# Reordered start-up of the attention phase: weight folding, mask casts, zero points and gates moved into the first pair's step, with new PSUM homes for the start-up products

A Trainium2 kernel in raw Bass, reviewed for correctness before it was run.

## The reference

~~~python
import numpy as np
import jax
import jax.numpy as jnp
def _softmax(x, axis=-1):
    return jax.nn.softmax(x, axis=axis)
def _gelu(x):
    return jax.nn.gelu(x, approximate=True)
def _silu(x):
    return jax.nn.silu(x)
def _sigmoid(x):
    return jax.nn.sigmoid(x)
def _layernorm(x, axis=-1, eps=1e-05):
    m = jnp.mean(x, axis=axis, keepdims=True)
    v = jnp.var(x, axis=axis, keepdims=True)
    return (x - m) / jnp.sqrt(v + eps)
def _scatter_add(tgt, idx, src, axis=0):
    return tgt.at[idx].add(src)
def _segment_sum(src, seg, n):
    return jax.ops.segment_sum(src, seg, n)
kernel_name = 'mk_flamingo_gated_d1_seqx_r8_4bc8f0'
def setup_inputs(seed: int=0):
    np.random.seed(seed)
    _w = jnp.asarray
    def _rec_inputs():
        import jax
        import jax.numpy as jnp
        _rk = jax.random.key(seed)
        x = -0.0003929 + 0.9999 * jax.random.normal(jax.random.fold_in(_rk, 1), (32, 64, 512), jnp.float32)
        _lenS = 64 - jax.random.randint(jax.random.fold_in(_rk, 7), (32,), 0, max(1, 64 // 4) + 1, jnp.int32)
        _lenS2 = 64 - jax.random.randint(jax.random.fold_in(_rk, 8), (32,), 0, max(1, 64 // 4) + 1, jnp.int32)
        _ctx_4096P = jax.random.normal(jax.random.fold_in(_rk, 11), (32, 16, 512), jnp.float32)
        _ctx_4096c = jax.random.dirichlet(jax.random.fold_in(_rk, 511), 0.3 * jnp.ones((16,), jnp.float32), (32, 64))
        _ctx_4096t = jnp.einsum('bsk,bkd->bsd', _ctx_4096c, _ctx_4096P)
        _ctx_4096t = _ctx_4096t * jax.lax.rsqrt(jnp.mean(jnp.square(_ctx_4096t)) + 1e-12) * 0.953939
        ctx_4096 = 2.81802e-05 + 1.00001 * (_ctx_4096t + 0.3 * jax.random.normal(jax.random.fold_in(_rk, 611), (32, 64, 512), jnp.float32))
        _g = jax.random.normal(jax.random.fold_in(_rk, 9001), (2, 1), jnp.float32)
        _g = jnp.sign(_g) * jnp.maximum(jnp.abs(_g), 1.0) + (_g == 0) * 1.0
        g_xattn = _g[0]
        g_ffn = _g[1]
        return (x, ctx_4096, g_xattn, g_ffn)
    x, ctx_4096, g_xattn, g_ffn = _rec_inputs()
    def _L0_xattn_setup():
        import jax, jax.numpy as jnp
        import numpy as np
        DIM = 64
        HEADS = 8
        DIM_HEAD = 64
        HIDDEN = HEADS * DIM_HEAD
        SCALE = DIM_HEAD ** (-0.5)
        key = jax.random.key(seed)
        ks = jax.random.split(key, 9)
        b, n = (8, 512)
        std = 1.0 / np.sqrt(DIM)
        return {'q': jax.random.normal(ks[0], (b, DIM, n), jnp.float32), 'k': jax.random.normal(ks[1], (b, DIM, n), jnp.float32), 'v': jax.random.normal(ks[2], (b, DIM, n), jnp.float32), 'Wq': jax.random.normal(ks[3], (HIDDEN, DIM), jnp.float32) * std, 'Wk': jax.random.normal(ks[4], (HIDDEN, DIM), jnp.float32) * std, 'Wv': jax.random.normal(ks[5], (HIDDEN, DIM), jnp.float32) * std, 'Wo': jax.random.normal(ks[6], (DIM, HIDDEN), jnp.float32) * (1.0 / np.sqrt(HIDDEN)), 'bo': jax.random.normal(ks[7], (DIM,), jnp.float32) * 0.01, 'g': jnp.ones((1, DIM, 1), jnp.float32)}
    _L0_xattn_all = _L0_xattn_setup()
    _L0_xattn_in = {k: v for k, v in _L0_xattn_all.items() if k in ('Wq', 'Wk', 'Wv', 'Wo', 'bo', 'g')}
    del _L0_xattn_all
    def _L0_ffn_setup():
        import jax, jax.numpy as jnp
        import numpy as np
        HIDDEN = 512
        INTER = 1376
        GROUPSIZE = 128
        PACK = 8
        def dequant_gptq(qweight, scales, zeros, groupsize):
            K = qweight.shape[0] * PACK
            N = qweight.shape[1]
            k = jnp.arange(K)
            q = qweight[k // PACK, :] >> (k % PACK * 4)[:, None] & 15
            n = jnp.arange(N)
            z = zeros[:, n // PACK] >> (n % PACK * 4)[None, :] & 15
            s = scales.astype(jnp.float32)
            zp = (z.astype(jnp.float32) + 1.0) * s
            g = k // groupsize
            return q.astype(jnp.float32) * s[g] - zp[g]
        key = jax.random.key(seed)
        ks = jax.random.split(key, 11)
        imax = 2147483647
        G_h = HIDDEN // GROUPSIZE
        G_i = (INTER + GROUPSIZE - 1) // GROUPSIZE
        x = (jax.random.normal(ks[0], (2, 256, HIDDEN), dtype=jnp.float32) * 0.5).astype(jnp.float16)
        return {'x': x, 'gate_qweight': jax.random.randint(ks[1], (HIDDEN // PACK, INTER), 0, imax, dtype=jnp.int32), 'gate_scales': (jax.random.uniform(ks[2], (G_h, INTER), dtype=jnp.float32) * 0.01 + 0.001).astype(jnp.float16), 'gate_zeros': jax.random.randint(ks[3], (G_h, INTER // PACK), 0, imax, dtype=jnp.int32), 'up_qweight': jax.random.randint(ks[4], (HIDDEN // PACK, INTER), 0, imax, dtype=jnp.int32), 'up_scales': (jax.random.uniform(ks[5], (G_h, INTER), dtype=jnp.float32) * 0.01 + 0.001).astype(jnp.float16), 'up_zeros': jax.random.randint(ks[6], (G_h, INTER // PACK), 0, imax, dtype=jnp.int32), 'down_qweight': jax.random.randint(ks[7], (INTER // PACK, HIDDEN), 0, imax, dtype=jnp.int32), 'down_scales': (jax.random.uniform(ks[8], (G_i, HIDDEN), dtype=jnp.float32) * 0.01 + 0.001).astype(jnp.float16), 'down_zeros': jax.random.randint(ks[9], (G_i, HIDDEN // PACK), 0, imax, dtype=jnp.int32)}
    _L0_ffn_all = _L0_ffn_setup()
    _L0_ffn_in = {k: v for k, v in _L0_ffn_all.items() if k in ('gate_qweight', 'gate_scales', 'gate_zeros', 'up_qweight', 'up_scales', 'up_zeros', 'down_qweight', 'down_scales', 'down_zeros')}
    del _L0_ffn_all
    return {'x': x, 'ctx_4096': ctx_4096, 'g_xattn': g_xattn, 'g_ffn': g_ffn, 'L0_xattn_Wq': _L0_xattn_in['Wq'], 'L0_xattn_Wk': _L0_xattn_in['Wk'], 'L0_xattn_Wv': _L0_xattn_in['Wv'], 'L0_xattn_Wo': _L0_xattn_in['Wo'], 'L0_xattn_bo': _L0_xattn_in['bo'], 'L0_xattn_g': _L0_xattn_in['g'], 'L0_ffn_gate_qweight': _L0_ffn_in['gate_qweight'], 'L0_ffn_gate_scales': _L0_ffn_in['gate_scales'], 'L0_ffn_gate_zeros': _L0_ffn_in['gate_zeros'], 'L0_ffn_up_qweight': _L0_ffn_in['up_qweight'], 'L0_ffn_up_scales': _L0_ffn_in['up_scales'], 'L0_ffn_up_zeros': _L0_ffn_in['up_zeros'], 'L0_ffn_down_qweight': _L0_ffn_in['down_qweight'], 'L0_ffn_down_scales': _L0_ffn_in['down_scales'], 'L0_ffn_down_zeros': _L0_ffn_in['down_zeros']}
def reference(x, ctx_4096, g_xattn, g_ffn, L0_xattn_Wq, L0_xattn_Wk, L0_xattn_Wv, L0_xattn_Wo, L0_xattn_bo, L0_xattn_g, L0_ffn_gate_qweight, L0_ffn_gate_scales, L0_ffn_gate_zeros, L0_ffn_up_qweight, L0_ffn_up_scales, L0_ffn_up_zeros, L0_ffn_down_qweight, L0_ffn_down_scales, L0_ffn_down_zeros):
    import jax
    import jax.numpy as jnp
    def _L0_xattn_ref(q, k, v, Wq, Wk, Wv, Wo, bo, g):
        import jax, jax.numpy as jnp
        import numpy as np
        DIM = 64
        HEADS = 8
        DIM_HEAD = 64
        HIDDEN = HEADS * DIM_HEAD
        SCALE = DIM_HEAD ** (-0.5)
        b = q.shape[0]
        qh = jnp.einsum('bcn,oc->bon', q, Wq).reshape(b, HEADS, DIM_HEAD, -1)
        kh = jnp.einsum('bcn,oc->bon', k, Wk).reshape(b, HEADS, DIM_HEAD, -1)
        vh = jnp.einsum('bcn,oc->bon', v, Wv).reshape(b, HEADS, DIM_HEAD, -1)
        qh = jax.nn.softmax(qh, axis=-2) * SCALE
        kh = jax.nn.softmax(kh, axis=-1)
        context = jnp.einsum('bhdn,bhen->bhde', kh, vh)
        out = jnp.einsum('bhde,bhdn->bhen', context, qh)
        out = out.reshape(b, HIDDEN, -1)
        out = jnp.einsum('bcn,oc->bon', out, Wo) + bo[None, :, None]
        norm = jnp.maximum(jnp.sqrt(jnp.sum(out * out, axis=1, keepdims=True)), 1e-12)
        return out / norm * g * np.sqrt(DIM)
    def _L0_ffn_ref(x, gate_qweight, gate_scales, gate_zeros, up_qweight, up_scales, up_zeros, down_qweight, down_scales, down_zeros):
        import jax, jax.numpy as jnp
        import numpy as np
        HIDDEN = 512
        INTER = 1376
        GROUPSIZE = 128
        PACK = 8
        def dequant_gptq(qweight, scales, zeros, groupsize):
            K = qweight.shape[0] * PACK
            N = qweight.shape[1]
            k = jnp.arange(K)
            q = qweight[k // PACK, :] >> (k % PACK * 4)[:, None] & 15
            n = jnp.arange(N)
            z = zeros[:, n // PACK] >> (n % PACK * 4)[None, :] & 15
            s = scales.astype(jnp.float32)
            zp = (z.astype(jnp.float32) + 1.0) * s
            g = k // groupsize
            return q.astype(jnp.float32) * s[g] - zp[g]
        B, S, H = x.shape
        x2 = x.reshape(-1, H).astype(jnp.float32)
        Wg = dequant_gptq(gate_qweight, gate_scales, gate_zeros, GROUPSIZE)
        Wu = dequant_gptq(up_qweight, up_scales, up_zeros, GROUPSIZE)
        Wd = dequant_gptq(down_qweight, down_scales, down_zeros, GROUPSIZE)
        gate = x2 @ Wg
        up = x2 @ Wu
        inter = gate * jax.nn.sigmoid(gate) * up
        out = (inter @ Wd).astype(jnp.float16)
        return out.reshape(B, S, H)
    x = x + jnp.tanh(g_xattn[0]) * _L0_xattn_ref(_layernorm(x, axis=-1), ctx_4096, ctx_4096, L0_xattn_Wq, L0_xattn_Wk, L0_xattn_Wv, L0_xattn_Wo, L0_xattn_bo, L0_xattn_g)
    x = x + jnp.tanh(g_ffn[0]) * _L0_ffn_ref(_layernorm(x, axis=-1), L0_ffn_gate_qweight, L0_ffn_gate_scales, L0_ffn_gate_zeros, L0_ffn_up_qweight, L0_ffn_up_scales, L0_ffn_up_zeros, L0_ffn_down_qweight, L0_ffn_down_scales, L0_ffn_down_zeros)
    return x
_drawn_inputs = setup_inputs
def setup_inputs(seed=0):
    import zlib
    import numpy as np
    out = dict(_drawn_inputs(seed))
    spreads = {'L0_xattn_g': (1.0, 0.2)}
    factors = {}
    for name, (base, spread) in spreads.items():
        noise = np.random.default_rng([zlib.crc32(name.encode()), seed]).standard_normal(out[name].shape)
        drawn = base * np.exp(spread * noise) if base else spread * noise
        out[name] = jnp.asarray(drawn.astype(out[name].dtype))
    for name, factor in factors.items():
        out[name] = (out[name] * factor).astype(out[name].dtype)
    return out
~~~

## The kernel before

This version passed the check below.

Parts that the change does not touch are left out, as marked.

~~~python
from contextlib import ExitStack
import concourse.bass as bass
from concourse import mybir
F32, F32R, BF16, F16, I32 = (mybir.dt.float32, mybir.dt.float32r, mybir.dt.bfloat16, mybir.dt.float16,
                             mybir.dt.int32)
ALU = mybir.AluOpType
ACT = mybir.ActivationFunctionType
AX = mybir.AxisListType
P = 128
BATCH, C, N = 32, 64, 512
HEADS, DH = 8, 64
O = HEADS * DH
OT = O // P
NT = N // P
PAIRS = BATCH // 2
EPS = 1e-5
INTER, GROUP, PACK = 1376, 128, 8
GH = N // GROUP
IT = (INTER + P - 1) // P
ROWS = BATCH * C
CHUNK = 512
CHUNKS = ROWS // CHUNK
TPC = CHUNK // P
XSCALE = 256.0
POOL_CONSTS = 25
DVE_CONSTS = 6
DOWNS = 4
assert IT == DOWNS * (PAIRS // 2 - 2 - GH) + 3
ZW = 16
ZROWS = GH * INTER // PACK // ZW
ZWD = 22
ZROWSD = IT * N // PACK // ZWD
# ... lines 33 to 53 left out
def attention(nc, x, ctx, g_xattn, wq, wk, wv, wo, bo, g, matrices, xall, stats2, ident, w_gu, d_int,
              ek, ekT, xT_hi, xT_lo, scale_T):
    with ExitStack() as st:
        def sb(name, shape, dt=F32):
            return st.enter_context(nc.sbuf_tensor(name, shape, dt))
        def sem(name):
            return st.enter_context(nc.semaphore(name))
# ... lines 61 to 115 left out
        zeros_plus = [nc.dram_tensor(f"zeros_plus{m}", shape, BF16, kind="Internal").ap()
# ... lines 117 to 119 left out
        s_rows16 = zero[0:2 * GH, 0:INTER].bitcast(F16)
        s_rows = packed[0:2 * GH, :].bitcast(F32)
        dve_pair, k_pair, act_pair = (st.enter_context(nc.psum_tensor(f"pair{i}", [P, 2, 512], F32)) for i in range(3))
        small = [st.enter_context(nc.psum_tensor(f"small{i}", [P, 512], F32)) for i in range(2)]
        k_pairs = [k_pair, act_pair]
        drain_ring = [k_pair[:, 0, :], k_pair[:, 1, :], act_pair[:, 0, :], act_pair[:, 1, :]]
        wq_ps, wk_ps, wo_ps = dve_pair[:, 0, :], dve_pair[:, 1, :], k_pair[:, 0, :]
        f_ps = [k_pair[:, 1, :], act_pair[:, 0, :]]
        wq_in, wk_in, wvo_in, small_in = (sem(n) for n in ("wq_in", "wk_in", "wvo_in", "small_in"))
        pool_consts, dve_consts = sem("pool_consts"), sem("dve_consts")
        weights_T, wT_ready, fold_mm, fold_ready = (sem(n) for n in ("weights_T", "wT_ready", "fold_mm", "fold_ready"))
        gate_parts = sem("gate_parts")
        wT_hi_ready, wT_lo_ready = sem("wT_hi_ready"), sem("wT_lo_ready")
        rden_step, norm_step, ss_bounded, bn2_done, yn_ready, rn_mm = (
            sem(n) for n in ("rden_step", "norm_step", "ss_bounded", "bn2_done", "yn_ready", "rn_mm"))
# ... lines 135 to 163 left out
        ctx_rows = ctx.rearrange("(p two) c n -> p (two c) n", two=2)
        def half(b):
            return slice(b * C, (b + 1) * C)
        def masks_made(eng):
            eng.wait_ge(pool_consts, POOL_CONSTS)
            eng.wait_ge(dve_consts, DVE_CONSTS)
        def load_weight_twice(eng, w, dst, done):
            for twice in range(2):
                eng.dma_start(dst[:, :, twice, :], w.rearrange("(t p) c -> p t c", p=P)).then_inc(done, 16)
        @block.sync
        def _(sp):
# ... lines 175 to 182 left out
            for b in range(2):
                sp.dma_start(bo_col[half(b), :], row(bo)).then_inc(small_in, 16)
                sp.dma_start(g_col[half(b), :], g.rearrange("one c two -> (one c) two")).then_inc(small_in, 16)
            sp.dma_start(tanh_col[:, :], row(g_xattn).to_broadcast([P, 1])).then_inc(small_in, 16)
            sp.wait_ge(dve_consts, 1)
            for m in range(2):
                sp.dma_start(zero_words[m * ZROWS:(m + 1) * ZROWS, 0:ZW],
                             matrices[m][2].rearrange("g w -> (g w)").rearrange("(r w) -> r w", w=ZW)
                             ).then_inc(zwords_in, 16)
            sp.dma_start(zero_words[2 * ZROWS:2 * ZROWS + ZROWSD, :],
                         matrices[2][2].rearrange("g w -> (g w)").rearrange("(r w) -> r w", w=ZWD)
                         ).then_inc(zwords_in, 16)
            sp.wait_ge(zplus_ready, 1)
            for m in range(2):
                sp.dma_start(zeros_plus[m].rearrange("g n -> (g n)").rearrange("(r n) -> r n", n=ZW * PACK),
                             zero_plus[m * ZROWS:(m + 1) * ZROWS, 0:ZW * PACK]).then_inc(zplus_out, 16)
            sp.dma_start(zeros_plus[2].rearrange("g n -> (g n)").rearrange("(r n) -> r n", n=ZWD * PACK),
                         zero_plus[2 * ZROWS:2 * ZROWS + ZROWSD, :]).then_inc(zplus_out, 16)
            def load_weights(p, kind, k, count):
                qweight = matrices[kind][0]
# ... lines 203 to 211 left out
                for c in range(count):
                    words = qweight[bass.ds((k + c) * (GROUP // PACK), rows // PACK), :]
                    sp.dma_start(packed[0:rows, c * cols:(c + 1) * cols],
                                 words.unsqueeze(1).to_broadcast([rows // PACK, PACK, cols])).then_inc(packed_in, 16)
            def step(p, par, project, combine, residual, following=None, more=True):
                if combine:
                    r = p - 1
# ... lines 219 to 224 left out
                    for b in range(2):
                        for part in range(2):
                            rows = b * C + part * HEADS
                            sp.dma_start(rden_rows[rows:rows + HEADS, :].bitcast(F32).rearrange("r (k m) -> r k m", m=C),
                                         rden_parts[half(b), part, :].bitcast(F32)).then_inc(rden_gathered, 16)
                if residual:
                    r2 = p - 2
# ... lines 232 to 265 left out
        def _(pool):
            made = [0]
            def then(ins):
                made[0] += 1
                ins.then_inc(pool_consts, 1)
                pool.wait_ge(pool_consts, made[0])
            def layernorm(p):
                pool.wait_ge(ln_stats, p + 1)
                moments(pool, stats[:, :], ln_work[:, :], inv_counts[:, :], half_eps[:, :], minus_half[:, 0:1], pool_step,
# ... lines 275 to 290 left out
                pool.wait_ge(x_hi, p + 1)
                pool.tensor_tensor(xs_lo[:, par, :], xn[:, :], xs_hi[:, par, :].bitcast(F32),
                                   ALU.subtract).then_inc(x_lo, 1)
            def step(p, par, residual, following=True):
                if following:
                    ctx_low(p + 1, 1 - par)
                    layernorm(p + 1)
                    x_low(p + 1, 1 - par)
                if residual:
                    inverse_norm(p - 2)
            then(pool.memset(ident[:, :], 0.0))
            then(pool.affine_select(out=ident[:, :], in_=ident[:, :], compare_op=ALU.not_equal, fill=1.0, base=0,
                                    pattern=[[-1, P]], channel_multiplier=1))
# ... lines 304 to 311 left out
            x_low(0, 0)
            then(pool.memset(head_of_row[:, :, :], 0.0))
            rows = head_of_row[:, :, :].rearrange("r t (e d) -> r t e d", e=2)
            for b in range(2):
                for part in range(2):
                    then(pool.affine_select(out=rows, in_=rows, compare_op=ALU.not_equal, fill=1.0,
                                            base=-(b * C + part * HEADS), pattern=[[-2, OT], [-1, 2], [0, DH]],
                                            channel_multiplier=1))
            then(pool.memset(batch_of_row[:, :], 0.0))
            rows = batch_of_row[:, :].rearrange("r (b c) -> r b c", b=2)
            for part in range(2):
                then(pool.affine_select(out=rows, in_=rows, compare_op=ALU.not_equal, fill=1.0, base=-2 * part,
                                        pattern=[[-1, 2], [0, C]], channel_multiplier=1))
            then(pool.iota(lane[:, :], [[0, 1]], base=0, channel_multiplier=4))
            then(pool.memset(head_sum[:, :, :], 0.0))
# ... lines 327 to 339 left out
            def second_moments(part):
# ... lines 341 to 346 left out
                pool.wait_ge(ln2_step, before + 8)
                pool.tensor_scalar(work[..., 6:7], work[..., 7:8], XSCALE, None, ALU.mult).then_inc(ln2_step, 1)
                pool.wait_ge(ln2_step, before + 9)
            second_moments(0)
# ... lines 351 to 359 left out
        def _(act):
# ... lines 361 to 363 left out
            def ctx_high(p, i, par):
                act.wait_ge(loaded[par], 32 * (i + 1))
                act.activation(cs_hi[:, par, :], ctx_raw[:, par, :], ACT.Copy).then_inc(c_hi, 1)
            def x_high(p, par):
                act.wait_ge(xn_ready, p + 1)
                act.activation(xs_hi[:, par, :], xn[:, :], ACT.Copy).then_inc(x_hi, 1)
            ctx_high(0, 0, 0)
            act.wait_ge(weights_T, 1)
            act.activation(wqT_hi[:, :], wq_ps, ACT.Copy).then_inc(wT_hi_ready, 1)
            act.wait_ge(weights_T, 2)
            act.activation(wkT_hi[:, :], wk_ps, ACT.Copy, scale=-1.0).then_inc(wT_hi_ready, 1)
            x_high(0, 0)
            act.wait_ge(weights_T, 3)
            act.activation(woT[:, :, :].rearrange("p t c -> p (t c)"), wo_ps[:, 0:OT * C], ACT.Copy).then_inc(wT_ready, 1)
            act.wait_ge(fold_mm, 1)
            act.wait_ge(dve_consts, DVE_CONSTS)
            for b in range(2):
                for e in range(2):
                    act.activation(foldT[half(b), b, e::2, :], f_ps[e][half(b), :].rearrange("c (h d) -> c h d", d=C)[:, e::2, :],
                                   ACT.Copy).then_inc(fold_ready, 1)
            act.wait_ge(pool_consts, POOL_CONSTS)
            act.activation(spread[:, :, :], head_of_row[:, :, :], ACT.Copy).then_inc(wT_ready, 1)
            act.activation(minus_spread[:, :, :], head_of_row[:, :, :], ACT.Copy, scale=-1.0).then_inc(wT_ready, 1)
            act.activation(spread_batch[:, :], batch_of_row[:, :], ACT.Copy).then_inc(wT_ready, 1)
            act.wait_ge(small_in, 16 * 5)
            act.activation(tanh_col[:, :], tanh_col[:, :], ACT.Tanh).then_inc(gate_parts, 1)
            def step(p, i, par, project, combine, residual, last=False, drain=False):
                r = p - 1
                first = isinstance(p, int) and p == 0
                def k_exp_tile(t, b):
                    act.wait_ge(k_max, 4 * p + t + 1)
                    if t == 0 and b == 0 and not first:
                        act.wait_ge(kt_mm, 4 * p)
                        act.wait_ge(kinv_ready, p)
                    act.activation(ek[:, b, t, :], k_pairs[t % 2][:, b, :], ACT.Exp, bias=kneg[:, b, t:t + 1],
                                   scale=-1.0, accum_out=ksum[:, k_slot(b, t):k_slot(b, t) + 1]).then_inc(k_exp, 1)
                def k_transposed(t):
                    act.wait_ge(kt_mm, 4 * p + t + 1)
                    act.activation(ekT[:, t, :, :], act_pair[:, :, :], ACT.Copy).then_inc(kt_evac, 1)
                def q_exp_tile(t):
                    act.wait_ge(q_mm, 4 * p + t + 1)
                    act.activation(eq[:, par, t, :, :], k_pair[:, :, :], ACT.Exp).then_inc(q_exp, 1)
                def denominators():
                    act.wait_ge(d_mm, r + 1)
                    act.activation(den[:, :], small[0][:, :], ACT.Copy).then_inc(d_evac, 1)
                def outputs():
                    act.wait_ge(f_mm, r)
                    act.activation(y0[:, :], small[1][:, :], ACT.Identity, bias=bo_col[:, 0:1]).then_inc(y_evac, 1)
                    act.activation(ysq[:, :], small[1][:, :], ACT.Square, bias=bo_col[:, 0:1]).then_inc(y_evac, 1)
                def context():
                    act.wait_ge(a_mm, r + 1)
                    act.activation(kctxT[:, :], small[0][:, :], ACT.Copy).then_inc(a_evac, 1)
                def squared_norms():
                    act.wait_ge(ss_mm, r)
                    act.activation(ss_rows[:, :], small[1][:, 0:P], ACT.Copy).then_inc(ss_evac, 1)
                if drain and combine:
                    outputs()
# ... lines 421 to 423 left out
                    act.wait_ge(scales_in, 32)
                    act.activation(s_rows, s_rows16, ACT.Copy, scale=1.0 / XSCALE).then_inc(s_cast, 1)
                    transposed(2, 3)
                    act.wait_ge(sT_mm, 1)
                    sT = drain_ring[3]
                    act.activation(scale_T[:, 0:IT - 1, :].rearrange("p i s -> p (i s)"), sT[:, 0:(IT - 1) * 8],
                                   ACT.Copy).then_inc(sT_ready, 1)
                    act.activation(scale_T[0:width(IT - 1), IT - 1, :], sT[0:width(IT - 1), (IT - 1) * 8:IT * 8],
                                   ACT.Copy).then_inc(sT_ready, 1)
                    transposed(3, 6)
                    squared_norms()
# ... lines 435 to 442 left out
                if not last:
                    ctx_high(p + 1, i + par, 1 - par)
                if combine:
                    denominators()
                k_exp_tile(0, 0)
                k_exp_tile(0, 1)
                if residual:
                    outputs()
                k_exp_tile(1, 0)
                k_exp_tile(1, 1)
                if not last:
                    x_high(p + 1, 1 - par)
                if residual:
                    squared_norms()
                k_exp_tile(2, 0)
                k_exp_tile(2, 1)
                if combine:
                    context()
                act.wait_ge(qmaxT_mm, p + 1)
                act.activation(qmax_rows[:, :], small[1][:, :], ACT.Copy).then_inc(qmaxT_evac, 1)
                k_exp_tile(3, 0)
                k_exp_tile(3, 1)
                for t in range(NT):
                    q_exp_tile(t)
                    k_transposed(t)
                    if t == 0:
                        act.wait_ge(ct_mm, p + 1)
                        act.activation(ctxT[:, :, :].rearrange("n t c -> n (t c)"), small[1][:, :],
                                       ACT.Copy).then_inc(ct_evac, 1)
            def transposed(first, end):
                for k in range(first, end):
                    act.wait_ge(xT_mm, k + 1)
                    act.activation(xT_hi[:, :, k * P:(k + 1) * P], drain_ring[k % 4].rearrange("k (g r) -> k g r", g=GH),
                                   ACT.Copy).then_inc(xT_hi_ready, 1)
            step(0, 0, 0, True, False, False)
            step(1, 0, 1, True, True, False)
# ... lines 479 to 488 left out
        def _(pe):
            pe.wait_ge(pool_consts, 2)
            pe.wait_ge(wq_in, 32)
            for t in range(OT):
# ... lines 493 to 495 left out
            for t in range(OT):
                last = pe.transpose(wk_ps[:, t * P:(t + 1) * P], wk_sb[:, t, :, :].rearrange("p a c -> p (a c)"), ident[:, :])
            last.then_inc(weights_T, 1)
            pe.wait_ge(wvo_in, 48)
            for t in range(OT):
                last = pe.transpose(wo_ps[:, t * C:(t + 1) * C], wo_sb[:, t * P:(t + 1) * P], ident[0:C, 0:C])
            last.then_inc(weights_T, 1)
            pe.wait_ge(wT_ready, 1)
            for h in range(HEADS):
                rows = half(h % 2)
                last = pe.matmul(f_ps[h % 2][:, h * C:(h + 1) * C], wv_sb[rows, h // 2, :, :].rearrange("p a c -> p (a c)"),
                                 woT[rows, h // 2, :], start=True, stop=True)
            last.then_inc(fold_mm, 1)
            pe.wait_ge(wT_lo_ready, 2)
            def step(p, i, par, project, combine, residual, drain=False):
                r = p - 1
                qpar = 1 - par
                def t_logits(t):
                    if not project:
                        return
                    if t == 0:
                        pe.wait_ge(x_hi, p + 1)
                        if residual:
                            pe.wait_ge(q_norm, 4 * r)
                        elif combine:
                            pe.wait_ge(t_max, 4 * p)
                    else:
                        pe.wait_ge(t_max, 4 * p + t)
                    for b in range(2):
                        last = pe.matmul(dve_pair[:, b, :], xs_hi[half(b), par, t * P:(t + 1) * P], wqT_hi[half(b), :],
                                         start=True, stop=True)
                    last.then_inc(t_mm, 1)
                def k_logits(t):
                    if not project:
                        return
                    if t == 0:
                        pe.wait_ge(c_lo, p + 1)
                        if combine:
                            pe.wait_ge(q_exp, 4 * p)
                        else:
                            pe.wait_ge(fold_ready, 4)
                    elif t == 1:
                        if combine:
                            pe.wait_ge(kt_evac, 4 * p)
                    else:
                        pe.wait_ge(k_exp, 8 * p + 2 * t - 2)
                    out, cols = k_pairs[t % 2], slice(t * P, (t + 1) * P)
                    for n, (w, c) in enumerate(((wkT_hi, cs_hi), (wkT_lo, cs_hi), (wkT_hi, cs_lo))):
                        for b in range(2):
                            last = pe.matmul(out[:, b, :], w[half(b), cols], c[half(b), par, :], start=(n == 0), stop=(n == 2))
                    last.then_inc(k_mm, 1)
                def output(t):
# ... lines 548 to 563 left out
                def denominators():
# ... lines 565 to 569 left out
                    if isinstance(p, int) and p == 1:
                        pe.wait_ge(pool_consts, POOL_CONSTS)
                    for tt in range(2):
                        for grp in range(4):
# ... lines 574 to 598 left out
                def q_max_rows():
                    if not project:
                        return
                    pe.wait_ge(t_max, 4 * p + 4)
                    if residual:
                        pe.wait_ge(ss_evac, r)
                    elif combine:
                        pe.wait_ge(ct_evac, r + 1)
                    for t in range(NT):
                        last = pe.transpose(small[1][:, t * P:(t + 1) * P],
                                            qmax[:, t, :, :].rearrange("n b h -> n (b h)"), ident[:, :])
                    last.then_inc(qmaxT_mm, 1)
                def fold_context():
                    if not combine:
                        return
                    pe.wait_ge(a_evac, r + 1)
# ... lines 615 to 636 left out
                def q_logits(t):
                    if not project:
                        return
                    if t == 0:
                        pe.wait_ge(k_exp, 8 * p + 6)
                        pe.wait_ge(x_lo, p + 1)
                        pe.wait_ge(qmaxT_evac, p + 1)
                        if not combine:
                            pe.wait_ge(wT_ready, 4)
                    else:
                        pe.wait_ge(q_exp, 4 * p + t)
                    cols = slice(t * P, (t + 1) * P)
                    for n, (w, v) in enumerate(((wqT_hi, xs_hi), (wqT_lo, xs_hi), (wqT_hi, xs_lo))):
                        for b in range(2):
                            pe.matmul(k_pair[:, b, :], w[half(b), cols], v[half(b), par, :], start=(n == 0), stop=False)
                    if t == 0:
                        pe.wait_ge(k_exp, 8 * p + 8)
# ... lines 654 to 657 left out
                def k_transposed(t):
                    if not project:
                        return
                    pe.wait_ge(pool_consts, 2)
                    if t > 0:
                        pe.wait_ge(kt_evac, 4 * p + t)
# ... lines 664 to 669 left out
                def ctx_transposed():
# ... lines 671 to 674 left out
                    for t in range(NT):
                        last = pe.transpose(small[1][:, t * P:(t + 1) * P], ctx_raw[:, par, t * P:(t + 1) * P], ident[:, :])
                    last.then_inc(ct_mm, 1)
                def spread_inverse_norm():
                    if not residual:
                        return
                    pe.wait_ge(rn_gathered, 32 * r)
                    if combine:
                        pe.wait_ge(m_evac, r + 1)
                    else:
                        pe.wait_ge(yn_ready, r - 1)
                    pe.matmul(small[0][:, :], spread_batch[0:C, :], rn_rows[0:C, :], start=True, stop=True).then_inc(rn_mm, 1)
                def ffn_input(*tiles):
                    for k in tiles:
# ... lines 689 to 731 left out
                        ffn_input(14)
                        spread_inverse_norm()
                        ffn_input(15)
                    return
                t_logits(0)
                k_logits(0)
                denominators()
                t_logits(1)
                k_logits(1)
                output(0)
                output(1)
                output(2)
                output(3)
# ... lines 745 to 781 left out
        def _(dve):
            def layernorm_stats(p, i, par):
# ... lines 784 to 786 left out
                dve.bn_stats(stats[:, :], xall[:, p, :]).then_inc(ln_stats, 1)
            def layernorm_apply(p):
                dve.wait_ge(rstd_ready, p + 1)
                if not (isinstance(p, int) and p == 0):
                    dve.wait_ge(x_lo, p)
                dve.tensor_scalar(xn[:, :], xall[:, p, :], ln_work[:, 0:1], ln_work[:, 7:8], ALU.subtract,
                                  ALU.mult).then_inc(xn_ready, 1)
            dve.memset(zero_words[:, :], 0).then_inc(dve_consts, 1)
            dve.memset(qmax[:, :, :, :], 0.0).then_inc(dve_consts, 1)
            layernorm_stats(0, 0, 0)
            dve.memset(foldT[:, :, :, :], 0.0).then_inc(dve_consts, 1)
            dve.memset(rden_rows[:, :].bitcast(F32), 0.0).then_inc(dve_consts, 1)
            dve.memset(rn_rows[:, :].bitcast(F32), 0.0).then_inc(dve_consts, 1)
            dve.memset(ss_sq[:, :], 0.0).then_inc(dve_consts, 1)
            layernorm_apply(0)
            for n, (ps, hi, lo, sign) in enumerate(((wq_ps, wqT_hi, wqT_lo, 1.0), (wk_ps, wkT_hi, wkT_lo, -1.0))):
                dve.wait_ge(wT_hi_ready, n + 1)
                dve.scalar_tensor_tensor(out=lo[:, :], in0=ps, scalar=sign, in1=hi[:, :].bitcast(F32), op0=ALU.mult,
                                         op1=ALU.subtract).then_inc(wT_lo_ready, 1)
            dve.wait_ge(zwords_in, 48)
            for e in range(PACK):
                last = dve.tensor_scalar(zero_ints[:, :, e], zero_words[:, :], 4 * e, 15, ALU.logical_shift_right,
                                         ALU.bitwise_and)
            last.then_inc(zints_ready, 1)
            dve.wait_ge(zints_ready, 1)
            dve.tensor_scalar(zero_plus[:, :], zero_ints[:, :, :].rearrange("p w e -> p (w e)"), 1.0, None,
                              ALU.add).then_inc(zplus_ready, 1)
            def gates():
                dve.wait_ge(gate_parts, 1)
                dve.tensor_scalar(gate_col[:, :], g_col[:, :], tanh_col[:, 0:1], float(C) ** 0.5, ALU.mult,
                                  ALU.mult).then_inc(gate_parts, 1)
                dve.wait_ge(gate_parts, 2)
                masks_made(dve)
                dve.tensor_scalar(nibble[:, :], lane[:, :], 31, None, ALU.bitwise_and).then_inc(nib, 1)
            def weight_rows(kind, k):
                return width(k) if kind == 2 and isinstance(k, int) else P
            def nibbles(p, kind, k, count):
                word = packed[0:weight_rows(kind, k), 0:count * matrices[kind][0].shape[1]]
                dve.wait_ge(packed_in, unpacked_in(p, kind))
                dve.tensor_scalar(word, word, nibble[0:weight_rows(kind, k), 0:1], 15, ALU.logical_shift_right,
                                  ALU.bitwise_and).then_inc(nib, 1)
            def less_zero(p, kind, k, count, part):
                rows, cols = weight_rows(kind, k), matrices[kind][0].shape[1]
# ... lines 830 to 839 left out
                if part == 0:
                    dve.wait_ge(zeros_in, 16 * (p - 1))
                    dve.wait_ge(nib, p)
                ins = dve.tensor_tensor(out, packed[0:rows, piece].unsqueeze(1), zero[0:rows, piece].unsqueeze(1), ALU.subtract)
                if done:
                    ins.then_inc(w_int, 1)
            def step(p, i, par, project, combine, residual, last=False, weights=None, drain=False):
                r, r2 = p - 1, p - 2
                def maxima(t):
                    dve.wait_ge(t_mm, 4 * p + t + 1)
                    dve.tensor_reduce(qmax[:, t, :, 0:HEADS], dve_pair[:, :, :].rearrange("n b (h d) -> n b h d", d=DH),
                                      AX.X, ALU.max).then_inc(t_max, 1)
                    dve.wait_ge(k_mm, 4 * p + t + 1)
                    dve.tensor_reduce(kneg[:, :, t], k_pairs[t % 2][:, :, :], AX.X, ALU.min).then_inc(k_max, 1)
                def normalise(t):
                    dve.wait_ge(b_mm, 4 * r + t + 1)
                    e = eq[:, 1 - par, t, :, :]
                    dve.tensor_tensor(e, e, dve_pair[:, :, :], ALU.mult).then_inc(q_norm, 1)
                def reciprocals():
                    dve.wait_ge(den_spread, 64 * (r + 1))
# ... lines 860 to 867 left out
                if project:
                    maxima(0)
                    if not last:
                        layernorm_stats(p + 1, i + par, 1 - par)
                    maxima(1)
                    if combine:
                        reciprocals()
                    if not last:
                        layernorm_apply(p + 1)
                    maxima(2)
                    maxima(3)
                if drain:
                    ffn_input(*((0, 4) if combine else (12, 14)))
                    if combine:
                        reciprocals()
                if isinstance(p, int) and p == 0:
                    gates()
                if drain and combine:
                    ffn_input(4, 8)
                if weights:
                    nibbles(p, *weights)
                if combine:
                    normalise(0)
                if residual:
                    dve.wait_ge(ss_spread, 32 * (r2 + 1))
                    dve.tensor_scalar(ss_max[:, :], ss_sq[:, :], 1e-24, None, ALU.max).then_inc(ss_bounded, 1)
                if combine:
                    dve.wait_ge(m_mm, r + 1)
# ... lines 896 to 909 left out
                    normalise(3)
                if drain:
                    ffn_input(*((10, 12) if combine else (14, 15)))
                if project:
                    dve.wait_ge(k_exp, 8 * p + 8)
                    dve.reciprocal(kinv[:, par, :], ksum[:, :]).then_inc(kinv_ready, 1)
                if residual:
                    dve.wait_ge(rn_mm, r2 + 1)
                    dve.wait_ge(y_evac, 2 * (r2 + 1))
                    dve.tensor_tensor(yn[:, :], y0[:, :], small[0][:, :], ALU.mult).then_inc(yn_ready, 1)
                    dve.wait_ge(yn_ready, r2 + 1)
                    dve.scalar_tensor_tensor(out=xall[:, r2, :], in0=yn[:, :], scalar=gate_col[:, 0:1],
                                             in1=xall[:, r2, :], op0=ALU.mult, op1=ALU.add).then_inc(x1_done, 1)
                    dve.wait_ge(x1_done, r2 + 1)
                    dve.bn_stats(stats2[:, r2, :], xall[:, r2, :]).then_inc(bn2_done, 1)
# ... lines 925 to 961 left out
def feed_forward(nc, xall, w_gu, d_int, xT_hi, xT_lo, scale_T, g_ffn, down_scales, out):
    with ExitStack() as st:
        def sb(name, shape, dt=F32):
            return st.enter_context(nc.sbuf_tensor(name, shape, dt))
        def sem(name):
            return st.enter_context(nc.semaphore(name))
# ... lines 968 to 976 left out
        bank = [st.enter_context(nc.psum_tensor(f"ffn_bank{i}", [P, 512], F32)) for i in range(8)]
# ... lines 978 to 990 left out
        def two_units_back(j, it, first):
            return last_unit(*last_unit(j, it, first))
        def projected(j, it, first=None):
            return (IT - 1 + TPC) * j + (it + 1 if it < IT - 1 else it + TPC)
        @block.sync
        def _(sp):
            sp.dma_start(tanh_col[:, :], g_ffn.rearrange("(c one) -> c one", one=1).to_broadcast([P, 1])).then_inc(small_in, 16)
            sp.dma_start(d_scale[:, :, :].rearrange("p g n -> p (g n)"),
                         down_scales.rearrange("g n -> (g n)").partition_broadcast(P)).then_inc(d_scale_in, 16)
# ... lines 1000 to 1019 left out
        def _(act):
            act.wait_ge(small_in, 16)
            act.activation(tanh_col[:, :], tanh_col[:, :], ACT.Tanh).then_inc(tanh_ready, 1)
            def high_down(k):
                act.wait_ge(d_scaled, k + 1)
                act.activation(wd_hi[0:width(k), k, :], wd[0:width(k), k % 2, :], ACT.Copy).then_inc(d_hi, 1)
            def open_sum(j, it, m, first):
                n, w = IT * j + it, width(it)
# ... lines 1028 to 1030 left out
                act.activation(acc[0:w, it % 3, m, :], gu_bank[m][0:w, :], ACT.Copy,
                               scale=scale_T[0:w, it, 4 * m:4 * m + 1]).then_inc(s0_done, 1)
            def sigmoid(j, it, first):
                n, w = IT * j + it, width(it)
# ... lines 1035 to 1038 left out
            def high_part(j, it, first):
                n, w = IT * j + it, width(it)
                act.wait_ge(inter_ready, n + 1)
                if not (first and it < 2):
                    act.wait_ge(down_mm, projected(*two_units_back(j, it, first)))
                act.activation(in_hi[0:w, it % 3, :], inter[0:w, :], ACT.Copy).then_inc(in_hi_ready, 1)
            def half_precision(j, t):
                act.wait_ge(down_mm, projected(j, IT - 1) - TPC + t + 1)
                act.activation(y16[:, t, :], y_bank[t][:, :], ACT.Copy).then_inc(y16_ready, 1)
            def chunk(j, first):
                for it in range(IT):
# ... lines 1050 to 1078 left out
        def _(pe):
            def gate_up(j, it, job, first):
# ... lines 1081 to 1090 left out
                pe.matmul(gu_bank[job % 4][0:w, :], lhsT, xT_hi[:, g, rows], start=True, stop=False)
                pe.matmul(gu_bank[job % 4][0:w, :], lhsT, xT_lo[:, g, rows], start=False, stop=True).then_inc(gu_mm, 1)
            def down_product(j, it, first, k):
                n, w, buf = IT * j + it, width(it), it % 3
# ... lines 1095 to 1125 left out
        def _(dve):
            def add_group(j, it, job):
# ... lines 1128 to 1133 left out
                dve.scalar_tensor_tensor(out=acc[0:w, it % 3, m, :], in0=gu_bank[job % 4][0:w, :],
                                         scalar=scale_T[0:w, it, 4 * m + g:4 * m + g + 1], in1=acc[0:w, it % 3, m, :],
                                         op0=ALU.mult, op1=ALU.add).then_inc(acc_done, 1)
            def activated(j, it, first):
                n, w, buf = IT * j + it, width(it), it % 3
# ... lines 1139 to 1144 left out
            def residual(j, t):
# ... lines 1146 to 1148 left out
                dve.scalar_tensor_tensor(out=xall[:, tile, :], in0=y16[:, t, :], scalar=tanh_col[:, 0:1],
                                         in1=xall[:, tile, :], op0=ALU.mult, op1=ALU.add).then_inc(out_ready, 1)
            def scale_down(k):
                w = width(k)
# ... lines 1153 to 1182 left out
_INS = ["x", "ctx_4096", "g_xattn", "g_ffn", "L0_xattn_Wq", "L0_xattn_Wk", "L0_xattn_Wv", "L0_xattn_Wo", "L0_xattn_bo",
        "L0_xattn_g", "L0_ffn_gate_qweight", "L0_ffn_gate_scales", "L0_ffn_gate_zeros", "L0_ffn_up_qweight",
        "L0_ffn_up_scales", "L0_ffn_up_zeros", "L0_ffn_down_qweight", "L0_ffn_down_scales", "L0_ffn_down_zeros"]
def build(nc, x, ctx, g_xattn, g_ffn, wq, wk, wv, wo, bo, g, gate_q, gate_s, gate_z, up_q, up_s, up_z, down_q, down_s,
          down_z, out):
    with ExitStack() as st:
        xall = st.enter_context(nc.sbuf_tensor("xall", [P, PAIRS, N], F32))
        stats2 = st.enter_context(nc.sbuf_tensor("stats2", [P, PAIRS, 6], F32))
        ident = st.enter_context(nc.sbuf_tensor("ident", [P, P], F32))
        w_gu = st.enter_context(nc.sbuf_tensor("w_gu", [P, 2, GH, INTER], BF16))
        d_int = st.enter_context(nc.sbuf_tensor("d_int", [P, IT, N], BF16))
        ek = st.enter_context(nc.sbuf_tensor("ek", [P, 2, OT, N], F32))
        ekT = st.enter_context(nc.sbuf_tensor("ekT", [P, NT, 2, O], F32))
        xT_hi, xT_lo = (t[:, :, :, :].rearrange("p a b c -> p (a b c)").bitcast(F16).rearrange("p (g r) -> p g r", g=GH)
                        for t in (ek, ekT))
        scale_T = st.enter_context(nc.sbuf_tensor("scale_T", [P, IT, 2 * GH], F32))
# ... lines 1199 to 1202 left out
def kernel(**inputs):
# ... lines 1204 to 1208 left out
    for name in _INS:
        a = np.ascontiguousarray(inputs[name])
        arrays[f"in_{name}"] = a
        args.append(nc.dram_tensor(f"in_{name}", a.shape, mybir.dt.from_np(a.dtype), kind="ExternalInput").ap())
    out = nc.dram_tensor("out_x", (BATCH, C, N), F32, kind="ExternalOutput").ap()
# ... lines 1214 to 1216 left out
~~~

## The change

Most of the start-up work used to stand ahead of the first pair's step in each engine's list. This version starts pair 0 as soon as the projection weights are transposed and split, and slots the Wv/Wo fold, the mask casts, the tanh gate and the GPTQ zero points into gaps of step 0. The transposes and fold products move to `act_pair` and the two `small` banks, so `dve_pair` and `k_pair` are free for the first logits. Layernorm of pair 1 runs on Pool between the two groups of mask constants, and each consumer waits only for the part it needs.

~~~diff
--- before.py
+++ after.py
@@ -21,9 +21,9 @@
 CHUNK = 512
 CHUNKS = ROWS // CHUNK
 TPC = CHUNK // P
 XSCALE = 256.0
-POOL_CONSTS = 25
+HEAD_MASKS, POOL_CONSTS = 13, 25
 DVE_CONSTS = 6
 DOWNS = 4
 assert IT == DOWNS * (PAIRS // 2 - 2 - GH) + 3
 ZW = 16
@@ -122,10 +122,10 @@
         dve_pair, k_pair, act_pair = (st.enter_context(nc.psum_tensor(f"pair{i}", [P, 2, 512], F32)) for i in range(3))
         small = [st.enter_context(nc.psum_tensor(f"small{i}", [P, 512], F32)) for i in range(2)]
         k_pairs = [k_pair, act_pair]
         drain_ring = [k_pair[:, 0, :], k_pair[:, 1, :], act_pair[:, 0, :], act_pair[:, 1, :]]
-        wq_ps, wk_ps, wo_ps = dve_pair[:, 0, :], dve_pair[:, 1, :], k_pair[:, 0, :]
-        f_ps = [k_pair[:, 1, :], act_pair[:, 0, :]]
+        wq_ps, wk_ps, wo_ps = act_pair[:, 0, :], act_pair[:, 1, :], small[0][:, :]
+        f_ps = [small[0][:, :], small[1][:, :]]
         wq_in, wk_in, wvo_in, small_in = (sem(n) for n in ("wq_in", "wk_in", "wvo_in", "small_in"))
         pool_consts, dve_consts = sem("pool_consts"), sem("dve_consts")
         weights_T, wT_ready, fold_mm, fold_ready = (sem(n) for n in ("weights_T", "wT_ready", "fold_mm", "fold_ready"))
         gate_parts = sem("gate_parts")
@@ -293,9 +293,10 @@
                                    ALU.subtract).then_inc(x_lo, 1)
             def step(p, par, residual, following=True):
                 if following:
                     ctx_low(p + 1, 1 - par)
-                    layernorm(p + 1)
+                    if not (isinstance(p, int) and p == 0):
+                        layernorm(p + 1)
                     x_low(p + 1, 1 - par)
                 if residual:
                     inverse_norm(p - 2)
             then(pool.memset(ident[:, :], 0.0))
@@ -316,8 +317,10 @@
                 for part in range(2):
                     then(pool.affine_select(out=rows, in_=rows, compare_op=ALU.not_equal, fill=1.0,
                                             base=-(b * C + part * HEADS), pattern=[[-2, OT], [-1, 2], [0, DH]],
                                             channel_multiplier=1))
+            assert made[0] == HEAD_MASKS, made[0]
+            layernorm(1)
             then(pool.memset(batch_of_row[:, :], 0.0))
             rows = batch_of_row[:, :].rearrange("r (b c) -> r b c", b=2)
             for part in range(2):
                 then(pool.affine_select(out=rows, in_=rows, compare_op=ALU.not_equal, fill=1.0, base=-2 * part,
@@ -374,20 +377,25 @@
             act.activation(wkT_hi[:, :], wk_ps, ACT.Copy, scale=-1.0).then_inc(wT_hi_ready, 1)
             x_high(0, 0)
             act.wait_ge(weights_T, 3)
             act.activation(woT[:, :, :].rearrange("p t c -> p (t c)"), wo_ps[:, 0:OT * C], ACT.Copy).then_inc(wT_ready, 1)
-            act.wait_ge(fold_mm, 1)
-            act.wait_ge(dve_consts, DVE_CONSTS)
-            for b in range(2):
-                for e in range(2):
-                    act.activation(foldT[half(b), b, e::2, :], f_ps[e][half(b), :].rearrange("c (h d) -> c h d", d=C)[:, e::2, :],
-                                   ACT.Copy).then_inc(fold_ready, 1)
-            act.wait_ge(pool_consts, POOL_CONSTS)
-            act.activation(spread[:, :, :], head_of_row[:, :, :], ACT.Copy).then_inc(wT_ready, 1)
-            act.activation(minus_spread[:, :, :], head_of_row[:, :, :], ACT.Copy, scale=-1.0).then_inc(wT_ready, 1)
-            act.activation(spread_batch[:, :], batch_of_row[:, :], ACT.Copy).then_inc(wT_ready, 1)
-            act.wait_ge(small_in, 16 * 5)
-            act.activation(tanh_col[:, :], tanh_col[:, :], ACT.Tanh).then_inc(gate_parts, 1)
+            def fold_weights():
+                act.wait_ge(fold_mm, 1)
+                act.wait_ge(dve_consts, DVE_CONSTS)
+                for b in range(2):
+                    for e in range(2):
+                        act.activation(foldT[half(b), b, e::2, :],
+                                       f_ps[e][half(b), :].rearrange("c (h d) -> c h d", d=C)[:, e::2, :],
+                                       ACT.Copy).then_inc(fold_ready, 1)
+            def masks():
+                act.wait_ge(pool_consts, HEAD_MASKS)
+                act.activation(spread[:, :, :], head_of_row[:, :, :], ACT.Copy).then_inc(wT_ready, 1)
+                act.activation(minus_spread[:, :, :], head_of_row[:, :, :], ACT.Copy, scale=-1.0).then_inc(wT_ready, 1)
+            def gates():
+                act.wait_ge(pool_consts, POOL_CONSTS)
+                act.activation(spread_batch[:, :], batch_of_row[:, :], ACT.Copy).then_inc(wT_ready, 1)
+                act.wait_ge(small_in, 16 * 5)
+                act.activation(tanh_col[:, :], tanh_col[:, :], ACT.Tanh).then_inc(gate_parts, 1)
             def step(p, i, par, project, combine, residual, last=False, drain=False):
                 r = p - 1
                 first = isinstance(p, int) and p == 0
                 def k_exp_tile(t, b):
@@ -445,13 +453,17 @@
                 if combine:
                     denominators()
                 k_exp_tile(0, 0)
                 k_exp_tile(0, 1)
+                if first:
+                    fold_weights()
                 if residual:
                     outputs()
                 k_exp_tile(1, 0)
                 k_exp_tile(1, 1)
-                if not last:
+                if first:
+                    masks()
+                if not (last or first):
                     x_high(p + 1, 1 - par)
                 if residual:
                     squared_norms()
                 k_exp_tile(2, 0)
@@ -461,11 +473,15 @@
                 act.wait_ge(qmaxT_mm, p + 1)
                 act.activation(qmax_rows[:, :], small[1][:, :], ACT.Copy).then_inc(qmaxT_evac, 1)
                 k_exp_tile(3, 0)
                 k_exp_tile(3, 1)
+                if first:
+                    x_high(p + 1, 1 - par)
                 for t in range(NT):
                     q_exp_tile(t)
                     k_transposed(t)
+                    if first and t == 0:
+                        gates()
                     if t == 0:
                         act.wait_ge(ct_mm, p + 1)
                         act.activation(ctxT[:, :, :].rearrange("n t c -> n (t c)"), small[1][:, :],
                                        ACT.Copy).then_inc(ct_evac, 1)
@@ -499,23 +515,25 @@
             pe.wait_ge(wvo_in, 48)
             for t in range(OT):
                 last = pe.transpose(wo_ps[:, t * C:(t + 1) * C], wo_sb[:, t * P:(t + 1) * P], ident[0:C, 0:C])
             last.then_inc(weights_T, 1)
-            pe.wait_ge(wT_ready, 1)
-            for h in range(HEADS):
-                rows = half(h % 2)
-                last = pe.matmul(f_ps[h % 2][:, h * C:(h + 1) * C], wv_sb[rows, h // 2, :, :].rearrange("p a c -> p (a c)"),
-                                 woT[rows, h // 2, :], start=True, stop=True)
-            last.then_inc(fold_mm, 1)
-            pe.wait_ge(wT_lo_ready, 2)
+            def fold_weights():
+                pe.wait_ge(wT_ready, 1)
+                for h in range(HEADS):
+                    rows = half(h % 2)
+                    last = pe.matmul(f_ps[h % 2][:, h * C:(h + 1) * C], wv_sb[rows, h // 2, :, :].rearrange("p a c -> p (a c)"),
+                                     woT[rows, h // 2, :], start=True, stop=True)
+                last.then_inc(fold_mm, 1)
             def step(p, i, par, project, combine, residual, drain=False):
                 r = p - 1
                 qpar = 1 - par
                 def t_logits(t):
                     if not project:
                         return
                     if t == 0:
                         pe.wait_ge(x_hi, p + 1)
+                        if not combine:
+                            pe.wait_ge(wT_hi_ready, 1)
                         if residual:
                             pe.wait_ge(q_norm, 4 * r)
                         elif combine:
                             pe.wait_ge(t_max, 4 * p)
@@ -532,9 +550,9 @@
                         pe.wait_ge(c_lo, p + 1)
                         if combine:
                             pe.wait_ge(q_exp, 4 * p)
                         else:
-                            pe.wait_ge(fold_ready, 4)
+                            pe.wait_ge(wT_lo_ready, 2)
                     elif t == 1:
                         if combine:
                             pe.wait_ge(kt_evac, 4 * p)
                     else:
@@ -603,8 +621,10 @@
                     if residual:
                         pe.wait_ge(ss_evac, r)
                     elif combine:
                         pe.wait_ge(ct_evac, r + 1)
+                    else:
+                        pe.wait_ge(fold_ready, 4)
                     for t in range(NT):
                         last = pe.transpose(small[1][:, t * P:(t + 1) * P],
                                             qmax[:, t, :, :].rearrange("n b h -> n (b h)"), ident[:, :])
                     last.then_inc(qmaxT_mm, 1)
@@ -641,9 +661,9 @@
                         pe.wait_ge(k_exp, 8 * p + 6)
                         pe.wait_ge(x_lo, p + 1)
                         pe.wait_ge(qmaxT_evac, p + 1)
                         if not combine:
-                            pe.wait_ge(wT_ready, 4)
+                            pe.wait_ge(wT_ready, 3)
                     else:
                         pe.wait_ge(q_exp, 4 * p + t)
                     cols = slice(t * P, (t + 1) * P)
                     for n, (w, v) in enumerate(((wqT_hi, xs_hi), (wqT_lo, xs_hi), (wqT_hi, xs_lo))):
@@ -677,8 +697,10 @@
                     last.then_inc(ct_mm, 1)
                 def spread_inverse_norm():
                     if not residual:
                         return
+                    if isinstance(p, int) and p == 2:
+                        pe.wait_ge(wT_ready, 4)
                     pe.wait_ge(rn_gathered, 32 * r)
                     if combine:
                         pe.wait_ge(m_evac, r + 1)
                     else:
@@ -734,8 +756,10 @@
                         ffn_input(15)
                     return
                 t_logits(0)
                 k_logits(0)
+                if not combine:
+                    fold_weights()
                 denominators()
                 t_logits(1)
                 k_logits(1)
                 output(0)
@@ -802,16 +826,17 @@
             for n, (ps, hi, lo, sign) in enumerate(((wq_ps, wqT_hi, wqT_lo, 1.0), (wk_ps, wkT_hi, wkT_lo, -1.0))):
                 dve.wait_ge(wT_hi_ready, n + 1)
                 dve.scalar_tensor_tensor(out=lo[:, :], in0=ps, scalar=sign, in1=hi[:, :].bitcast(F32), op0=ALU.mult,
                                          op1=ALU.subtract).then_inc(wT_lo_ready, 1)
-            dve.wait_ge(zwords_in, 48)
-            for e in range(PACK):
-                last = dve.tensor_scalar(zero_ints[:, :, e], zero_words[:, :], 4 * e, 15, ALU.logical_shift_right,
-                                         ALU.bitwise_and)
-            last.then_inc(zints_ready, 1)
-            dve.wait_ge(zints_ready, 1)
-            dve.tensor_scalar(zero_plus[:, :], zero_ints[:, :, :].rearrange("p w e -> p (w e)"), 1.0, None,
-                              ALU.add).then_inc(zplus_ready, 1)
+            def zero_points():
+                dve.wait_ge(zwords_in, 48)
+                for e in range(PACK):
+                    last = dve.tensor_scalar(zero_ints[:, :, e], zero_words[:, :], 4 * e, 15, ALU.logical_shift_right,
+                                             ALU.bitwise_and)
+                last.then_inc(zints_ready, 1)
+                dve.wait_ge(zints_ready, 1)
+                dve.tensor_scalar(zero_plus[:, :], zero_ints[:, :, :].rearrange("p w e -> p (w e)"), 1.0, None,
+                                  ALU.add).then_inc(zplus_ready, 1)
             def gates():
                 dve.wait_ge(gate_parts, 1)
                 dve.tensor_scalar(gate_col[:, :], g_col[:, :], tanh_col[:, 0:1], float(C) ** 0.5, ALU.mult,
                                   ALU.mult).then_inc(gate_parts, 1)
@@ -843,8 +868,9 @@
                 ins = dve.tensor_tensor(out, packed[0:rows, piece].unsqueeze(1), zero[0:rows, piece].unsqueeze(1), ALU.subtract)
                 if done:
                     ins.then_inc(w_int, 1)
             def step(p, i, par, project, combine, residual, last=False, weights=None, drain=False):
+                first = isinstance(p, int) and p == 0
                 r, r2 = p - 1, p - 2
                 def maxima(t):
                     dve.wait_ge(t_mm, 4 * p + t + 1)
                     dve.tensor_reduce(qmax[:, t, :, 0:HEADS], dve_pair[:, :, :].rearrange("n b (h d) -> n b h d", d=DH),
@@ -871,18 +897,19 @@
                         layernorm_stats(p + 1, i + par, 1 - par)
                     maxima(1)
                     if combine:
                         reciprocals()
-                    if not last:
+                    if not (last or first):
                         layernorm_apply(p + 1)
                     maxima(2)
                     maxima(3)
+                    if first:
+                        layernorm_apply(p + 1)
+                        zero_points()
                 if drain:
                     ffn_input(*((0, 4) if combine else (12, 14)))
                     if combine:
                         reciprocals()
-                if isinstance(p, int) and p == 0:
-                    gates()
                 if drain and combine:
                     ffn_input(4, 8)
                 if weights:
                     nibbles(p, *weights)
@@ -912,8 +939,10 @@
                     ffn_input(*((10, 12) if combine else (14, 15)))
                 if project:
                     dve.wait_ge(k_exp, 8 * p + 8)
                     dve.reciprocal(kinv[:, par, :], ksum[:, :]).then_inc(kinv_ready, 1)
+                if first:
+                    gates()
                 if residual:
                     dve.wait_ge(rn_mm, r2 + 1)
                     dve.wait_ge(y_evac, 2 * (r2 + 1))
                     dve.tensor_tensor(yn[:, :], y0[:, :], small[0][:, :], ALU.mult).then_inc(yn_ready, 1)
~~~

## The check

The check is the build for the chip, then a run in the instruction-level simulator with its race detector on. The run must end, and the outputs must be finite and agree with the reference within bounds. The ways it can end:

A. it passes
B. a data race: two accesses to the same memory (SBUF, PSUM or DRAM) that nothing orders, a PSUM bank conflict among them
C. a semaphore race: a wait that different increments can meet, or an increment or clear that is not ordered with a wait and can change what the wait sees
D. deadlock or hang: instructions wait on each other for ever, whether the build finds the cycle, the simulator stops, or the run times out
E. NaN or inf turns up in an output or on the way
F. wrong values: finite, but they differ from the reference by more than the check allows
G. a read of memory that was never written or still holds another tile's data, or an access out of bounds
H. the build refuses the kernel: no space, an operand or instruction that the hardware rules do not allow, or a check of the builder such as low-precision accumulation
I. the chip stops the program with an error

## The review, before the run

**PSUM homes.**
- `wq_ps` and `wk_ps` are now the two banks of `act_pair`. ACT reads them for the high parts and DVE for the low parts. The next PE write there is `k_logits(1)` of step 0, which has no wait of its own. PE has already passed `pe.wait_ge(wT_lo_ready, 2)` in `k_logits(0)`. DVE reaches 2 only after `wT_hi_ready` 2, so both readers are finished. Safe.
- `wo_ps` and `f_ps[0]` share `small[0]`. PE's fold waits for `wT_ready` 1, which is ACT's copy of `wo_ps`. Safe.
- `f_ps` fills `small[0]` and `small[1]`. The next PE write is `q_max_rows` at p=0, with its new `pe.wait_ge(fold_ready, 4)`. The `denominators` of p=1 follow it in PE order, and so does the read of `foldT`. Safe.
- `dve_pair` and `k_pair` have no earlier user. `t_logits(0)` needs only `wqT_hi`, covered by `wT_hi_ready` 1. `wqT_lo` is covered by the later wait for 2.
- ACT on one `act_pair` bank beside DVE or PE on the other means different banks. The odd and even fold heads also use different banks.

**Counts.**
- `wT_ready` goes woT 1, spread 2, minus_spread 3, spread_batch 4, all from ACT. `q_logits(0)` waits for 3, which covers both head masks.
- `spread_batch` is waited for only under `isinstance(p, int) and p == 2`. If p=2 is a loop value, that wait is never emitted. PE has still waited for `ct_evac` 1 in step 1's `q_max_rows`, and ACT issues that after `gates()`. The read stays ordered through ACT's in-order completion.
- `HEAD_MASKS` is 13: two for `ident`, five for `head_of_row`, six in the elided lines. The eight elided lines fit six constants plus `layernorm(0)` and `ctx_low`, and the assert guards the count.
- `gate_parts` still goes ACT 1, then DVE 2.

**Cycles in step 0.**
- Pool's `layernorm(1)` waits for `ln_stats` 2. DVE gives that after `maxima(0)`, which needs only `t_logits(0)` and `k_logits(0)`. Those need `x_hi` 1, `c_lo` 1 and the weight splits, all earlier on Pool, ACT and DVE.
- ACT's `fold_weights` needs `fold_mm`, which PE issues right after `k_logits(0)`. `k_logits(2)` needs `k_exp` 2, which ACT gives before its fold. `k_logits(3)` needs `k_exp` 4, after it. No cycle.
- `x_high(1)` waits for `xn_ready` 2, given after `maxima(3)` and `rstd_ready` 2. It is now after `k_exp_tile(3, 1)`, so it cannot block a tile that DVE needs.
- DVE `gates()` waits for ACT's tanh, issued after `q_exp_tile(0)`. `kinv` comes before `gates()` on DVE, so step 1's `kinv_ready` wait is not involved. Pool reaches 25 without any of this.

**Single buffers.**
- `ln_work` is rewritten by `layernorm(1)` after Pool's `x_low(0, 0)`. That call waits for `x_hi` 1, hence for DVE's `layernorm_apply(0)`.
- `xn` is rewritten after `x_lo` 1. Pool skips only the p=0 call, so `layernorm(1)` still runs exactly once.
- `nibble` is written later, but DVE's `t_mm` waits in step 1 come back through `t_max` increments issued after it.
- The memsets of `rden_rows` and `rn_rows` still precede SP's gathers through `zplus_ready`.

**Least trusted place.** SP stops at `sp.wait_ge(zplus_ready, 1)` before its steps. `zero_points()` now follows `maxima(3)`, and DVE has already needed `loaded` for pair 1 in `layernorm_stats(1)`. If pair 1's load came after that SP wait, SP and DVE would hang. The load is in elided code. `ctx_raw` has two buffers, ACT takes pair 1 at the head of step 0, and SP's step takes `par` and `more`. All of this points to both pairs being loaded in the prologue and p+2 in the steps.

A second doubt is SBUF aliasing. By count the buffers are tight, and the fold now reads `wv_sb` and `woT` while ACT may write `ek`. A view inside `ek` could race; views in `eq`, `ekT` or `packed` would stay ordered for these two. Nothing shown places them in `ek`.

**Numerics.** The operands and operations are unchanged.

Chances: A 0.81, B 0.06, C 0.01, D 0.07, E 0.01, F 0.01, G 0.01, H 0.02, I 0.00.

Forecast: A

## The result

The version passed the check. It also gave the right result on a Trainium2 chip.

## Why

The pass rests on every moved piece still having an order, by a wait or through one engine's issue order, between its last reader and the next writer of the same bytes. Four places carried most of the risk.

**`act_pair` as the home of the weight transposes.**
- `wq_ps` and `wk_ps` are its two banks. ACT reads them for the high parts and DVE reads them for the low parts.
- The next PE write there is `k_logits(1)` of step 0, and its branch waits only `if combine`. The order comes from one call earlier, where `k_logits(0)` now has `pe.wait_ge(wT_lo_ready, 2)`.
- DVE gives the second increment after `dve.wait_ge(wT_hi_ready, n + 1)` with n = 1, so both engines have finished with both banks.
- `t_logits(1)`, which PE issues before `k_logits(1)`, also waits for `t_max` 1, and DVE gives that after both low-part operations.
- Waiting for 1 in `k_logits(0)`, or putting the wait only in `q_logits`, would have left the `wkT_lo` product of `k_logits(0)` unordered with DVE's write of `wkT_lo`. Not run.

**`small[0]` and `small[1]` as the home of Wo and the fold.**
- `wo_ps` and `f_ps[0]` are the same bank. PE's `fold_weights` starts with `pe.wait_ge(wT_ready, 1)`, which is ACT's copy of `wo_ps`.
- PE's next shown write to `small[1]` in step 0 is `q_max_rows`. The old branches wait only for `residual` or `combine`, so they give pair 0 no wait on the fold there. The change adds `else: pe.wait_ge(fold_ready, 4)`.
- Whether that line alone gives the order is not shown. `k_logits(3)` waits for `k_exp` 4, which ACT gives after its fold copies, so the order would already hold if PE issues `k_logits(3)` before `q_max_rows`; that part of PE's list is left out. If it does not, the transposed maxima could land on fold products that ACT had not yet copied. Not run.
- Even heads take rows 0 to 63 and `f_ps[0]`; odd heads take rows 64 to 127 and `f_ps[1]`. In the fold the two row halves of the array therefore never write one bank.
- ACT reads only the `e::2` heads of each bank, which are the columns that were written.

**Split mask counts.**
- `wT_ready` counts woT, spread, minus_spread, spread_batch as 1 to 4. The wait in `q_logits` fell from 4 to 3, matching what `masks()` gives.
- `spread_batch` has its own wait for 4 at p equal to 2. Even if that p is a loop value and the wait is not emitted, ACT issues `gates()` before the first `ct_evac`, and PE's `q_max_rows` in step 1 waits for `ct_evac` 1.
- ACT's `masks()` waits for `HEAD_MASKS`, and the assert ties that number to the constants issued so far.

**No cycle in step 0.**
- On Pool, `layernorm(1)` now comes before the later constants, so those constants wait for `ln_stats` 2.
- On DVE, that increment follows `maxima(0)`, which needs only the first logits on PE.
- On ACT, `gates()` needs all 25 constants. It comes after every `k_exp_tile` of the step and after `q_exp_tile(0)`, so the maxima do not depend on it.
- Leaving the wait for `POOL_CONSTS` in the ACT prologue would not have closed a cycle in the shown code, but it would have held back ACT's first `k_exp_tile`. Pool would wait for `ln_stats` 2; DVE gives that after `maxima(0)`, which needs only the weight splits, `x_high(0, 0)` and the context parts of pair 0, all issued earlier. `k_logits(2)` needs ACT's exponentials, and nothing Pool needs for its constants comes after that point in the shown code. Not run.

The single-copy `xn` and `ln_work` hold because `layernorm(1)` follows Pool's `x_low(0, 0)`, DVE's `layernorm_apply(1)` waits for `x_lo` 1, and Pool skips the old call only at p equal to 0.

The arithmetic is the same operations on the same operands. The evidence does not settle the lines left out: where pair 1 is loaded relative to `sp.wait_ge(zplus_ready, 1)`, what `layernorm_stats` waits for, and how SBUF views alias. The pass shows that these do not fail, not which line makes them hold. No run with a single wait removed is shown.

## On a chip

The page "PSUM — Partial Sum Buffer" of the Trainium skill says that two engines in one bank and quadrant at once raise an error and can return wrong data, so the waits that keep the engines apart in the new PSUM homes matter on a chip too. Here the chip also gave the right result; other timings of the same waits were not run.

## The review in hindsight

The forecast was right. The step that decided it was following the `act_pair` reuse back one call: "PE has already passed `pe.wait_ge(wT_lo_ready, 2)` in `k_logits(0)`." The write in `k_logits(1)` has no wait of its own for pair 0, and stopping there would have given a false race. The wait for `t_max` 1 in `t_logits(1)` orders that write as well, which the review does not name. The same holds for `small[1]`, closed by the new wait for `fold_ready` 4, and for `spread_batch`, closed through `ct_evac` even if the wait at p equal to 2 is not emitted.

Its strongest doubt, that SP's `zplus_ready` wait might stand before the load of pair 1, lay in lines left out and was kept as a doubt with a fair weight. The run shows no hang.

One real weakness: "By count the buffers are tight" has no count behind it, and the aliasing doubt built on it names no line. It also calls the `wT_hi_ready` wait the cover for `wqT_hi` without noting that `x_hi` 1 already implies it, since ACT issues `x_high(0, 0)` after both high-part copies.

## What to carry to other kernels

When start-up work is moved into the first trip of a pipeline, list the trip's writes that have no wait because earlier trips did not exist, and find for each new tenant of the bank the wait that now covers it; here `q_max_rows` got a new branch and `k_logits(1)` was covered by waits in earlier calls. When one counted wait is split into smaller ones, number the increments in issue order and check that each reader waits for its own number. After moving a call between engines' prologue and step, walk each engine's list once to see that no wait stands before the work that would release it.
